# A change to a kernel

A Trainium2 kernel in Tile. Each change is traced through the code before it is run; then its result is given, and at the end why.

## The inputs

From the reference program:

~~~python
kernel_name = 'mk_xattn_seq_d4_seqx_r8_47b00c'
~~~

The reference program's inputs, by name, type and shape:

~~~text
x: float32 [16, 56, 256]
ctx_1024: float32 [16, 1500, 128]
pos_1xS: int32 [1, 56]
mask_BxS2_bk0: bool [16, 1500]
mask_BxS_ik0: int32 [16, 56]
L0_xattn_W_mem: float32 [256, 128]
L0_xattn_W_gate: float32 [256, 512]
L0_xattn_b_gate: float32 [256]
L0_xattn_norm_w: float32 [256]
L1_xattn_ln_q_g: float32 [256]
L1_xattn_ln_q_b: float32 [256]
L1_xattn_Wq: float32 [256, 1024]
L1_xattn_Wkv: float32 [128, 2048]
L1_xattn_Wo: float32 [1024, 256]
L1_xattn_attn_gate: float32 [1]
L1_xattn_ln_ff_g: float32 [256]
L1_xattn_ln_ff_b: float32 [256]
L1_xattn_W1: float32 [256, 1024]
L1_xattn_W2: float32 [1024, 256]
L1_xattn_ff_gate: float32 [1]
L2_xattn_ln_in_w: float32 [256]
L2_xattn_ln_post_attn_w: float32 [256]
L2_xattn_ln_post_cross_w: float32 [256]
L2_xattn_v_qkv: float32 [256, 768]
L2_xattn_l_qkv: float32 [256, 768]
L2_xattn_v_dense: float32 [256, 256]
L2_xattn_l_dense: float32 [256, 256]
L2_xattn_cq_w: float32 [256, 128]
L2_xattn_ckv_w: float32 [128, 256]
L2_xattn_cdense_w: float32 [128, 256]
L2_xattn_v_gate: float32 [256, 688]
L2_xattn_v_up: float32 [256, 688]
L2_xattn_v_down: float32 [688, 256]
L2_xattn_l_gate: float32 [256, 688]
L2_xattn_l_up: float32 [256, 688]
L2_xattn_l_down: float32 [688, 256]
L3_xattn_ln_q_g: float32 [256]
L3_xattn_ln_q_b: float32 [256]
L3_xattn_Wq: float32 [256, 1024]
L3_xattn_Wkv: float32 [128, 2048]
L3_xattn_Wo: float32 [1024, 256]
L3_xattn_attn_gate: float32 [1]
L3_xattn_ln_ff_g: float32 [256]
L3_xattn_ln_ff_b: float32 [256]
L3_xattn_W1: float32 [256, 1024]
L3_xattn_W2: float32 [1024, 256]
L3_xattn_ff_gate: float32 [1]
~~~

## The kernel

This version passes the check below. Parts that the changes do not touch are left out, as marked.

~~~python
from contextlib import ExitStack
from functools import partial
import concourse.bass as bass
import concourse.tile as tile
from concourse import mybir
from concourse.masks import make_identity
from concourse._compat import with_exitstack
F32 = mybir.dt.float32
F32R = mybir.dt.float32r
BF16 = mybir.dt.bfloat16
I32 = mybir.dt.int32
U32 = mybir.dt.uint32
U8 = mybir.dt.uint8
AF = mybir.ActivationFunctionType
ALU = mybir.AluOpType
AX = mybir.AxisListType
PSUM = bass.MemoryType.PSUM
B, N, M = 16, 56, 1500
D, DM = 256, 128
G = 4
NG = B // G
T = G * N
NT = G // 2
TP = 2 * N
NC, CP = 12, 125
NS, SW = 3, 500
VW = 33
KV = NC * 4 * VW + 32
H = 16
R = H * N
FFI = 1024
I2 = 688
NF2 = 6
BIG = 1.0e30
LOWEST = -3.0e38
VEC = {
# ... lines 37 to 45 left out
GATE = {"L1_attn": 0, "L1_ff": 1, "L3_attn": 2, "L3_ff": 3}
@with_exitstack
def tile_kernel(ctx: ExitStack, tc: tile.TileContext, a, layers=4, groups=NG):
    nc = tc.nc
    const = ctx.enter_context(tc.tile_pool(name="const", bufs=1))
    wpool = ctx.enter_context(tc.tile_pool(name="w", bufs=3))
    kpool = ctx.enter_context(tc.tile_pool(name="ctxp", bufs=2))
    mpool = ctx.enter_context(tc.tile_pool(name="mask", bufs=2))
    big = ctx.enter_context(tc.tile_pool(name="big", bufs=2))
    ppool = ctx.enter_context(tc.tile_pool(name="pp", bufs=6))
    ptpool = ctx.enter_context(tc.tile_pool(name="ptp", bufs=4))
    xpool = ctx.enter_context(tc.tile_pool(name="xp", bufs=2))
    tpool = ctx.enter_context(tc.tile_pool(name="tp", bufs=5))
    small = ctx.enter_context(tc.tile_pool(name="small", bufs=12))
    ps_s = ctx.enter_context(tc.tile_pool(name="ps_s", bufs=3, space=PSUM))
    ps_t = ctx.enter_context(tc.tile_pool(name="ps_t", bufs=2, space=PSUM))
    ps_o = ctx.enter_context(tc.tile_pool(name="ps_o", bufs=1, space=PSUM))
    ps_m = ctx.enter_context(tc.tile_pool(name="ps_m", bufs=2, space=PSUM))
    def psum(pool, tag):
        return pool.tile([128, 512], F32, tag=tag, name=tag)
    def mm():
        return psum(ps_m, "mm")
    def turn():
        return psum(ps_t, "t")
    def stat(w):
        return small.tile([128, w], F32, tag="stat", name="stat", padded_shape=[128, 16])
    def few(w):
        return small.tile([128, w], F32, tag="few", name="few", padded_shape=[128, 8])
    def tmp(name):
        return tpool.tile([128, 512], F32, tag="tmp", name=name)
    def load_kt(b):
        kt = kpool.tile([DM, M], F32, tag="kt", name="kt")
        nc.sync.dma_start(kt, a["ctxT"][b])
        return kt
    def load_kv(b):
        kv = kpool.tile([CP, KV], F32, tag="kv", name="kv")[:, : NC * DM].rearrange(
            "p (c d) -> p c d", c=NC
        )
        nc.sync.dma_start(kv, a["ctx"][b])
        return kv
    def load_ctx(b):
        return load_kt(b), load_kv(b)
    def load_mask(b):
        m32 = mpool.tile([128, M // 4], U32, tag="m32", bufs=1, name="m32")
        nc.sync.dma_start(m32, a["mask_k"][b : b + 1, :].to_broadcast([128, M // 4]))
        mb = mpool.tile([128, M], BF16, tag="mb", name="mb")
        nc.gpsimd.tensor_scalar(mb, m32.bitcast(U8), BIG, -BIG, ALU.mult, ALU.add)
        return mb
    def load_w(*parts, tag="w", bufs=None):
        w = wpool.tile([128, 2048], F32, tag=tag, bufs=bufs, name=tag)
        got, at = [], 0
        for src, c, f in parts:
            view = w[:, at : at + c * f].rearrange("p (c f) -> p c f", c=c)
            rows = src.shape[0]
            full = rows // 128
            nc.sync.dma_start(
                view[:, :full, :], src[: full * 128, :].rearrange("(c p) f -> p c f", p=128)
            )
            if rows % 128:
                nc.sync.dma_start(view[: rows % 128, full, :], src[full * 128 :, :])
            got.append(view)
            at += c * f
        return got
    xs = [const.tile([TP, NT, D], F32, name=f"x{gi}") for gi in range(groups)]
    def load_x(gi):
        nc.sync.dma_start(
            xs[gi], a["x"][gi * T : (gi + 1) * T, :].rearrange("(i p) d -> p i d", p=TP)
        )
    ident = const.tile([128, 128], F32, name="ident")
    make_identity(nc, ident)
    sizes = {"hm": 18, "m_pair": 2 * 64, "causal": N, "vecs": 22, "gates": 4, "rope": 33}
    tables = const.tile([128, sum(sizes.values())], F32, name="tables")
    at, views = 0, {}
# ... lines 119 to 125 left out
    l2w = const.tile([128, 768], F32, name="l2w")
    ck, cv = l2w[:, :DM], l2w[:, DM : 2 * DM]
    cd = l2w[:, 2 * DM :].rearrange("p (g d) -> p g d", g=2)
    nml = const.tile([TP, 128], F32, name="nml")
    ones = const.tile([128, 1], F32, name="ones")
    eps5 = const.tile([128, 1], F32, name="eps5")
    eps6 = const.tile([128, 1], F32, name="eps6")
    nc.vector.memset(eps5, 1e-5)
    nc.vector.memset(eps6, 1e-6)
    vm = const.tile([128, B, N], BF16, name="vm")
    nvm = const.tile([128, B, N], BF16, name="nvm")
    rope = const.tile([TP, 32], F32, name="rope")
    def fill_constants():
# ... lines 139 to 144 left out
        tt = ppool.tile([128, M], I32, tag="p", name="tt")
        nc.sync.dma_start(tt[:, : B * N], a["token_types"].to_broadcast([128, B * N]))
        is1 = ppool.tile([128, M], F32, tag="p", name="is1")
# ... lines 148 to 152 left out
        room = ppool.tile([128, M], F32, tag="p", name="room")[:N]
# ... lines 154 to 168 left out
    def scalar_copy(out, in_, scale=1.0):
        nc.scalar.activation(out, in_, AF.Copy, scale=scale)
    def to_T(xn):
        p = mm()
        for c in range(2):
            for i in range(NT):
                nc.tensor.transpose(
                    p[:, c * T + i * TP : c * T + (i + 1) * TP],
                    xn[:, i, c * 128 : (c + 1) * 128],
                    ident[:TP, :TP],
                )
        return p[:, : 2 * T].rearrange("p (c t) -> p c t", c=2)
    def layernorm_T(x, g, b):
# ... lines 182 to 191 left out
        xn = xpool.tile([TP, NT, D], F32, tag="xn", name="xn")
# ... lines 193 to 198 left out
        xT = xpool.tile([128, 2, T], F32, tag="xT", bufs=5, name="xT")
# ... lines 200 to 206 left out
    def rms_rstd(x):
        ss = stat(NT)[:TP]
        sq = xpool.tile([TP, NT, D], F32, tag="xn", name="sq")
        for i in range(NT):
            nc.scalar.activation(sq[:, i, :], x[:, i, :], AF.Square, accum_out=ss[:, i : i + 1])
        rstd = stat(NT)[:TP]
        nc.scalar.activation(rstd, ss, AF.Sqrt, bias=eps6[:TP], scale=1.0 / D)
        nc.vector.reciprocal(rstd, rstd)
        return rstd
    def rmsnorm_T(x, w, gi, masked):
        rstd = rms_rstd(x)
        xn = xpool.tile([TP, NT, D], F32, tag="xn", name="xn")
# ... lines 219 to 224 left out
        if not masked:
            xT = xpool.tile([128, 2, T], F32, tag="xT", bufs=5, name="xT")
# ... lines 227 to 232 left out
        for m in (vm, nvm):
            xT = xpool.tile([128, 2, T], F32, tag="xT", bufs=5, name="xT")
# ... lines 235 to 242 left out
    def attend(qa, rows, kt, kv, mask, ot):
        for g0 in range(0, rows, 256):
            gw = min(256, rows - g0)
            ps = []
            for off in range(g0, g0 + gw, 128):
                n = min(128, g0 + gw - off)
                p = ppool.tile([128, M], F32, tag="p", name="p")
# ... lines 250 to 275 left out
            for c0 in range(0, NC, step):
# ... lines 277 to 285 left out
                pt = ptpool.tile([CP, 512], F32, tag="pt", name="pt")
# ... lines 287 to 297 left out
    def long_tile(name):
        return big.tile([128, 1920], F32, tag="qT", name=name)
    memory_w, halves_of, queries = [], {}, {}
    def pre0(gi):
        x = xs[gi]
        load_x(gi)
        if not gi:
            w = wpool.tile([128, 2048], F32, tag="w", name="w")
# ... lines 306 to 316 left out
        qT = l0[:, 3 * T : 3 * T + 64 * G].rearrange("p (b n) -> p b n", b=G)
# ... lines 318 to 321 left out
    def load_pair(n):
        kvs = []
        for b in (2 * n, 2 * n + 1):
            if n % 3:
                kv = big.tile([128, 2 * R], F32, tag=("ot", "hT")[n % 3 - 1], name="kv_")
                kv = kv[:CP, : NC * DM].rearrange("p (c d) -> p c d", c=NC)
                nc.sync.dma_start(kv, a["ctx"][b])
            else:
                kv = load_kv(b)
            kvs.append(kv)
        halves_of[n] = kvs
    def turn_pair(n):
        kts = [
            kpool.tile([DM, M], F32, tag="kt", name="kt"),
            big.tile([128, 2 * R], F32, tag="qa", name="kt_")[:, :M],
        ]
        kvs = halves_of[n]
        for s in range(NS):
            for i in range(2):
                t = turn()
                for j in range(4):
                    last = nc.tensor.transpose(
                        t[:, j * CP : (j + 1) * CP], kvs[i][:, 4 * s + j, :], ident[:CP, :CP]
                    )
                dst = kts[i][:, s * SW : (s + 1) * SW]
                if (i + s) % 2:
                    nc.vector.tensor_copy(dst, t[:, :SW])
                else:
                    scalar_copy(dst, t[:, :SW])
        halves_of[n] = kts, kvs, last.ins.name
    def first0(gi, state):
        if not gi:
            load_pair(1)
            w = memory_w[0]
            nc.sync.dma_start(w[:, 256:1536], a["L0_w"][:, 256:])
            nc.sync.dma_start(w[:, 1536:1792], a["b_gate"].to_broadcast([128, D]))
            nc.sync.dma_start(w[:, 1792:], a["norm_w"].to_broadcast([128, D]))
            turn_pair(0)
            scores_pair(0)
    def scores_pair(n):
        kts, kvs, turned_at = halves_of[n]
        qT = queries[n * 2 // G]
        b0 = n * 2 % G
        p = ppool.tile([128, M], F32, tag="p", name="p")
        mx = few(NS)
        for s in range(NS):
            sc = psum(ps_s, "sc")
            cols = slice(s * SW, (s + 1) * SW)
            for i in range(2):
                product = nc.tensor.matmul(
                    sc[i * 64 : (i + 1) * 64, :SW], qT[:, b0 + i, :], kts[i][:, cols],
                    start=True, stop=True,
                )
                tc.add_manual_dep(
# ... lines 376 to 378 left out
                    ),
                    reason="products in halves stand together",
                )
            nc.vector.tensor_scalar(
                p[:, cols], sc[:, :SW], 1.0, LOWEST, ALU.mult, ALU.max,
                accum_out=mx[:, s : s + 1],
            )
        nm = few(1)
        nc.vector.tensor_reduce(nm, mx[:, :NS], AX.X, ALU.max, negate=True)
        den = few(1)
        nc.scalar.activation(p, p, AF.Exp, bias=nm, accum_out=den)
        nc.vector.reciprocal(den, den)
        halves_of[n] = kvs, p, den
    def att0(gi, state, then):
        hT, cT = state
        for b0 in range(0, G, 2):
            if b0 + 2 == G:
                then()
            at = (gi * G + b0) // 2
            if at + 2 < B // 2:
                load_pair(at + 2)
            if at + 1 < B // 2:
                turn_pair(at + 1)
                scores_pair(at + 1)
            kvs, p, den = halves_of.pop(at)
            o = psum(ps_o, "o")
            for c0 in range(0, NC, 4):
                t = turn()
                for j in range(4):
                    nc.tensor.transpose(
                        t[:CP, j * 128 : (j + 1) * 128],
                        p[:, (c0 + j) * CP : (c0 + j + 1) * CP], ident,
                    )
                pt = ptpool.tile([CP, 512], F32, tag="pt", name="pt")
                if c0 == 0:
                    nc.vector.tensor_copy(pt, t[:CP])
                else:
                    scalar_copy(pt, t[:CP])
                for j in range(4):
                    c = c0 + j
                    for i in range(2):
                        nc.tensor.matmul(
                            o[i * 64 : (i + 1) * 64, :DM],
                            pt[:, j * 128 + i * 64 : j * 128 + (i + 1) * 64], kvs[i][:, c, :],
                            start=(c == 0), stop=(c == NC - 1), skip_group_check=True,
                        )
            on = mpool.tile([128, 2, T], F32, tag="own", bufs=1, name="on").rearrange(
                "p s t -> p (s t)"
            )[:, :DM]
            nc.vector.tensor_scalar(on, o[:, :DM], den, None, ALU.mult)
            t = turn()
            nc.tensor.transpose(t[:, :128], on, ident)
            scalar_copy(
# ... lines 432 to 436 left out
    def post0(gi, state):
        x = xs[gi]
        hT, cT = state
        w = memory_w[0]
        w_memT = w[:, 256:512]
        w_gateT = w[:, 512:1536].rearrange("p (c f) -> p c f", c=4)
        bg_b, nw_b = w[:TP, 1536:1792], w[:TP, 1792:]
        mp = mm()
        for c in range(2):
            nc.tensor.matmul(
                mp[:, c * T : (c + 1) * T], w_memT[:, c * 128 : (c + 1) * 128], cT,
                start=True, stop=True,
            )
        mT = xpool.tile([128, 2, T], F32, tag="xT", bufs=5, name="mT")
        scalar_copy(mT, mp[:, : 2 * T].rearrange("p (c t) -> p c t", c=2))
        gp = mm()
        for i in range(NT):
            for f in range(4):
                src = hT if f < 2 else mT
                nc.tensor.matmul(
                    gp[:TP, i * D : (i + 1) * D], src[:, f % 2, i * TP : (i + 1) * TP],
                    w_gateT[:, f, :], start=(f == 0), stop=(f == 3),
                )
        gate = xpool.tile([TP, NT, D], F32, tag="xn", name="gate")
        for i in range(NT):
            nc.vector.tensor_add(gate[:, i, :], gp[:TP, i * D : (i + 1) * D], bg_b)
        nc.scalar.activation(gate, gate, AF.Sigmoid)
        np_ = mm()
        for i in range(NT):
            nc.tensor.matmul(
                np_[:TP, i * D : (i + 1) * D], cT[:, i * TP : (i + 1) * TP], w_memT,
                start=True, stop=True,
            )
        nc.vector.tensor_mul(
# ... lines 471 to 474 left out
        for i in range(NT):
            nc.vector.scalar_tensor_tensor(
                x[:, i, :], x[:, i, :], rstd[:, i : i + 1], nw_b, ALU.mult, ALU.mult
            )
    heads_w = {}
    def pre13(name, gi):
        x = xs[gi]
        (wq,) = load_w((a[name + "_Wq"], 2, H * 64))
        xT = layernorm_T(x, name + "_ln_q_g", name + "_ln_q_b")
        qT = long_tile("qT")[:, : 8 * T].rearrange("p (j t) -> p j t", j=8)
        for j0 in range(0, 8, 2):
            p = mm()
            for j in range(2):
                for c in range(2):
                    nc.tensor.matmul(
                        p[:, j * T : (j + 1) * T],
                        wq[:, c, (j0 + j) * 128 : (j0 + j + 1) * 128], xT[:, c, :],
                        start=(c == 0), stop=(c == 1),
                    )
            scalar_copy(
                qT[:, j0 : j0 + 2, :], p[:, : 2 * T].rearrange("p (j t) -> p j t", j=2), 0.125
            )
        return {"qT": qT}
    def absorbed(name, qT, pr):
        wkT = heads_w[name][0]
        tok = slice(pr * TP, (pr + 1) * TP)
        qa = big.tile([128, 2, H, N], F32, tag="qa", name="qa")
        for j0 in range(0, 8, 4):
            halves = [turn() for _ in range(2)]
            for j in range(4):
                for e in range(2):
                    nc.tensor.matmul(
                        halves[e][:, j * TP : (j + 1) * TP],
                        wkT[e * 64 : (e + 1) * 64, j0 + j, :],
                        qT[e * 64 : (e + 1) * 64, j0 + j, tok],
                        start=True, stop=True,
                    )
            for e in range(2):
                for b in range(2):
                    src = halves[e][:, : 4 * TP].rearrange("p (j b n) -> p b j n", b=2, n=N)[:, b]
                    dst = qa[:, b].rearrange("p (j e) n -> p e j n", e=2)[:, e, j0 : j0 + 4]
                    if b:
                        nc.vector.tensor_copy(dst, src)
                    else:
                        scalar_copy(dst, src)
        return qa
    def att13(name, gi, state, then):
        qT = state["qT"]
        wv = heads_w[name][1][:, 0, :]
        oT = big.tile([128, 8, T], F32, tag="hT", bufs=2, name="oT")
        qa = state["qa"]
        for pr in range(NT):
            tok = slice(pr * TP, (pr + 1) * TP)
            ot = big.tile([128, 2, H, N], F32, tag="ot", name="ot")
            for b in range(2):
                bi = gi * G + pr * 2 + b
                if b:
                    if pr + 1 < NT:
                        after = absorbed(name, qT, pr + 1)
                    else:
                        then()
                attend(
                    qa[:, b].rearrange("p h n -> p (h n)"), R, *load_ctx(bi), load_mask(bi),
                    ot[:, b].rearrange("p h n -> p (h n)"),
                )
            for j0 in range(0, 8, 4):
                p = turn()
                for j in range(4):
                    for e in range(2):
                        h = 2 * (j0 + j) + e
                        nc.tensor.matmul(
                            p[e * 64 : (e + 1) * 64, j * TP : (j + 1) * TP],
                            wv[:, h * 64 : (h + 1) * 64], ot[:, :, h, :],
                            start=True, stop=True,
                        )
                scalar_copy(
                    oT[:, j0 : j0 + 4, tok], p[:, : 4 * TP].rearrange("p (j t) -> p j t", j=4)
                )
            qa = after
        state["oT"] = oT
    def first13(name, gi, state):
        if name not in heads_w:
            heads_w[name] = load_w(
                (a[name + "_WkT"], 8, DM), (a[name + "_Wv"], 1, H * 64), tag="wl", bufs=1
            )
        state["qa"] = absorbed(name, state["qT"], 0)
    def post13(name, gi, state):
        x = xs[gi]
        oT = state["oT"]
        gc = GATE[name + "_attn"]
        (wo,) = load_w((a[name + "_Wo"], 8, D))
        p = mm()
        for i in range(NT):
            for j in range(8):
                nc.tensor.matmul(
                    p[:TP, i * D : (i + 1) * D], oT[:, j, i * TP : (i + 1) * TP], wo[:, j, :],
                    start=(j == 0), stop=(j == 7),
                )
        xf = x.rearrange("p i d -> p (i d)")
        nc.vector.scalar_tensor_tensor(
            xf, p[:TP, : NT * D], gates[:TP, gc : gc + 1], xf, ALU.mult, ALU.add
        )
        (w1,) = load_w((a[name + "_W1"], 2, FFI))
        xT = layernorm_T(x, name + "_ln_ff_g", name + "_ln_ff_b")
        hT = big.tile([128, 8, T], F32, tag="hT", bufs=2, name="hT")
        for j0 in range(0, 8, 2):
            p = mm()
            for j in range(2):
                for c in range(2):
                    nc.tensor.matmul(
                        p[:, j * T : (j + 1) * T],
                        w1[:, c, (j0 + j) * 128 : (j0 + j + 1) * 128], xT[:, c, :],
                        start=(c == 0), stop=(c == 1),
                    )
            nc.scalar.activation(
                hT[:, j0 : j0 + 2, :], p[:, : 2 * T].rearrange("p (j t) -> p j t", j=2), AF.Gelu
            )
        (w2,) = load_w((a[name + "_W2"], 8, D))
        p = mm()
        for i in range(NT):
            for j in range(8):
                nc.tensor.matmul(
                    p[:TP, i * D : (i + 1) * D], hT[:, j, i * TP : (i + 1) * TP], w2[:, j, :],
                    start=(j == 0), stop=(j == 7),
                )
        nc.vector.scalar_tensor_tensor(
            xf, p[:TP, : NT * D], gates[:TP, gc + 1 : gc + 2], xf, ALU.mult, ALU.add
        )
    def self_attention(qT, kT, vb, b, cT):
        tok = slice(b * N, (b + 1) * N)
        sp = mm()
        for c in range(2):
            qblk = tmp("qblk")[:, : 8 * N].rearrange("p (h n) -> p h n", h=8)
            nc.vector.tensor_tensor(
                qblk, qT[:, c, tok].unsqueeze(1).to_broadcast([128, 8, N]),
                m_self.unsqueeze(2).to_broadcast([128, 8, N]), ALU.mult,
            )
            for j in range(4):
                at = (c * 4 + j) * N
                nc.tensor.matmul(
                    sp[:TP, at : at + N],
                    qblk[:, 2 * j : 2 * j + 2, :].rearrange("p h n -> p (h n)"),
                    kT[:, c, tok], start=True, stop=True,
                )
        s = tmp("s")[:TP, : 8 * N].rearrange("p (j k) -> p j k", j=8)
        nc.vector.tensor_tensor(
            s, sp[:TP, : 8 * N].rearrange("p (j k) -> p j k", j=8),
            causal.unsqueeze(1).to_broadcast([TP, 8, N]), ALU.add,
        )
        mx = stat(8)[:TP]
        nc.vector.tensor_reduce(mx, s, AX.X, ALU.max)
        nc.vector.tensor_tensor(s, s, mx.unsqueeze(2).to_broadcast([TP, 8, N]), ALU.subtract)
        nc.scalar.activation(s, s, AF.Exp)
        den = stat(8)[:TP]
        nc.vector.tensor_reduce(den, s, AX.X, ALU.add)
        nc.vector.reciprocal(den, den)
        nc.vector.tensor_tensor(s, s, den.unsqueeze(2).to_broadcast([TP, 8, N]), ALU.mult)
        for c in range(2):
            t = mm()
            for j in range(4):
                nc.tensor.transpose(
                    t[:N, j * TP : (j + 1) * TP], s[:, c * 4 + j, :], ident[:TP, :TP]
                )
            pt = tmp("pts")[:N, : 8 * N]
            scalar_copy(pt, t[:N, : 8 * N])
            o = mm()
            for j in range(4):
                nc.tensor.matmul(
                    o[j * 32 : (j + 1) * 32, :TP],
                    vb[:, c * 128 + j * 32 : c * 128 + (j + 1) * 32],
                    pt[:, j * TP : (j + 1) * TP], start=True, stop=True,
                )
            own = tmp("own")[:, :TP].rearrange("p (h n) -> p h n", h=2)
            nc.vector.tensor_tensor(
                own, o[:, :TP].rearrange("p (h n) -> p h n", h=2),
                m_two.unsqueeze(2).to_broadcast([128, 2, N]), ALU.mult,
            )
            nc.vector.tensor_add(cT[:, c, tok], own[:, 0], own[:, 1])
    def pre2(gi):
# ... lines 654 to 656 left out
        wql, ld = load_w((a["L2_l_qkv"], 2, 3 * D), (a["L2_l_dense"], 2, D))
        (cqw,) = load_w((a["L2_cq_w4"], 2, 4 * DM))
        xe = rmsnorm_T(x, "L2_ln_in_w", gi, True)
        experts = [(xe[0], wqv, 0), (xe[0], wqv, 1), (xe[1], wql, 0), (xe[1], wql, 1)]
        l2 = long_tile("l2")
        qkT = l2[:, : 4 * T].rearrange("p (c t) -> p c t", c=4)
        for i in range(NT):
            p = mm()
            for n, (xT, w, c) in enumerate(experts):
                nc.tensor.matmul(
                    p[:TP, :512], xT[:, c, i * TP : (i + 1) * TP], w[:, c, 0:512],
# ... lines 668 to 673 left out
            def tabl(lo, hi):
                return rope[:, lo:hi].unsqueeze(1).to_broadcast([TP, 32, hi - lo])
            nc.vector.tensor_tensor(qk, pv, tabl(0, 16), ALU.mult)
            nc.vector.tensor_tensor(qr[:, :, 0:8], pv[:, :, 8:16], tabl(16, 24), ALU.mult)
            nc.vector.tensor_tensor(qr[:, :, 8:16], pv[:, :, 0:8], tabl(24, 32), ALU.mult)
            nc.vector.tensor_add(qk, qk, qr)
            flat = qk.rearrange("p h d -> p (h d)")
            t = mm()
            for c in range(4):
                nc.tensor.transpose(
# ... lines 684 to 689 left out
        for b0 in range(0, G, 2):
            p = mm()
            for b in range(2):
                tok = slice((b0 + b) * N, (b0 + b + 1) * N)
                for n, (xT, w, c) in enumerate(experts):
                    nc.tensor.matmul(
                        p[:N, b * D : (b + 1) * D], xT[:, c, tok], w[:, c, 512:768],
# ... lines 697 to 699 left out
        cT = xpool.tile([128, 2, T], F32, tag="xT", bufs=5, name="cT")
        for b in range(G):
            self_attention(qkT[:, 0:2, :], qkT[:, 2:4, :], v[:, b, :], b, cT)
        ce = l2[:, : 4 * T].rearrange("p (n c t) -> p n c t", n=2, c=2)
        for n, m in enumerate((vm, nvm)):
            mrow = m[:, gi * G : (gi + 1) * G, :].rearrange("p b n -> p (b n)")
            nc.vector.tensor_tensor(
                ce[:, n], cT, mrow.unsqueeze(1).to_broadcast([128, 2, T]), ALU.mult
            )
        p = mm()
        for i in range(NT):
            for n in range(2):
# ... lines 712 to 716 left out
        nc.vector.tensor_add(xf, xf, p[:TP, : NT * D])
        xT = rmsnorm_T(x, "L2_ln_post_cross_w", gi, False)
        cq = l2[:, 4 * T : 8 * T].rearrange("p (g t) -> p g t", g=4)
        for g0 in range(0, 4, 2):
            p = mm()
            for g in range(2):
                for c in range(2):
                    nc.tensor.matmul(
                        p[:, g * T : (g + 1) * T], cqw[:, c, (g0 + g) * DM : (g0 + g + 1) * DM],
                        xT[:, c, :], start=(c == 0), stop=(c == 1),
                    )
            pv = p[:, : 2 * T].rearrange("p (g t) -> p g t", g=2)
            dst = cq[:, g0 : g0 + 2, :]
            scalar_copy(dst.bitcast(F32R), pv, 8.0 ** -0.5)
            nc.vector.scalar_tensor_tensor(
                dst[64:].bitcast(F32R), pv[64:], 8.0 ** -0.5, dst[64:], ALU.mult, ALU.subtract
            )
        return {"cq": cq, "ccT": l2[:, : 2 * T].rearrange("p (g t) -> p g t", g=2)}
    cross = {}
    def keys_values(b, state):
        made = {}
        state["made"][b % G] = made
        kt = load_kt(b)
        kh, kl = (big.tile([128, 2 * R], F32, tag="qa", name=n)[:, :M] for n in ("kh", "kl"))
        made["k"] = kh, kl
        vc = kpool.tile([CP, KV], F32, tag="kv", name="vc")
        made["v"] = vc
        vcs = vc[:, : NC * 4 * VW].rearrange("p (c g d) -> p c g d", c=NC, g=4)
        nc.gpsimd.memset(vcs[:, :, :, 32:33], 1.0)
        nc.gpsimd.memset(vc[:, NC * 4 * VW :], 0.0)
        qs = mpool.tile([128, 4, 4, N], F32, tag="mb", name="qs")
        made["q"] = qs
        cq = state["cq"][:, :, b % G * N : (b % G + 1) * N]
        nc.gpsimd.tensor_tensor(
            qs.bitcast(F32R), cq.unsqueeze(2).to_broadcast([128, 4, 4, N]),
            m_four.unsqueeze(1).unsqueeze(3).to_broadcast([128, 4, 4, N]), ALU.mult,
        )
        for s in range(NS):
            p = turn()
            cols = slice(s * SW, (s + 1) * SW)
            nc.tensor.matmul(p[:, :SW], ck, kt[:, cols], start=True, stop=True)
            scalar_copy(kh[:, cols].bitcast(F32R), p[:, :SW])
            nc.vector.tensor_tensor(
                kl[:, cols].bitcast(F32R), p[:, :SW], kh[:, cols], ALU.subtract
            )
            yield
        for c0 in range(0, NC, 4):
            p = turn()
            for c in range(c0, c0 + 4):
                nc.tensor.matmul(
                    p[:CP, (c - c0) * DM : (c - c0 + 1) * DM], kt[:, c * CP : (c + 1) * CP],
                    cv, start=True, stop=True,
                )
            scalar_copy(
                vcs[:, c0 : c0 + 4, :, 0:32],
                p[:CP, : 4 * DM].rearrange("p (c g d) -> p c g d", c=4, g=4),
            )
            yield
    def made_of(n):
        gi, at = divmod(n, 2 * G)
        return cross[gi]["made"][at // 2]
    def ask(n):
        made = made_of(n)
        k4s = made.setdefault("k4", {})
        for g in (n % 2 * 2, n % 2 * 2 + 1):
            k4s[g] = ppool.tile([128, M], F32, tag="p", name="k4")
            for i in range(4):
                nc.sync.dma_start(
                    k4s[g][i * 32 : (i + 1) * 32], made["k"][i % 2][g * 32 : (g + 1) * 32]
                )
    def maxima(n):
        made = made_of(n)
        mx = small.tile([TP, 4, NS], F32, tag="mx", bufs=2, name="mx")
        for k in range(4):
            g, e = n % 2 * 2 + k // 2, k % 2
            q = made["q"][:, g, 2 * e : 2 * e + 2, :].rearrange("p h n -> p (h n)").bitcast(F32R)
            for s in range(NS):
                cols = slice(s * SW, (s + 1) * SW)
                sc = psum(ps_s, "sc")
                nc.tensor.matmul(
                    sc[:TP, :SW], q, made["k4"][g][:, cols].bitcast(F32R), start=True, stop=True
                )
                nc.vector.tensor_scalar(
                    sc[:TP, :SW], sc[:TP, :SW], 1.0, LOWEST, ALU.mult, ALU.max,
                    accum_out=mx[:, k, s : s + 1],
                )
                yield
        nm = few(4)[:TP]
        nc.vector.tensor_reduce(nm, mx, AX.X, ALU.max, negate=True)
        nc.vector.tensor_copy(nml[:, 0:4].bitcast(F32R), nm)
        nc.vector.tensor_tensor(nml[:, 4:8].bitcast(F32R), nm, nml[:, 0:4], ALU.subtract)
        t = turn()
        nc.tensor.transpose(t[:, :TP], nml, ident[:TP, :TP])
        if "room" not in made:
            made["room"] = big.tile([128, 2 * R], F32, tag="ot", name="cross")
        sh = made["room"][:, n % 2 * 4 * TP : (n % 2 + 1) * 4 * TP].rearrange(
            "p (k q) -> p k q", k=4
        )
        nc.vector.tensor_tensor(
            sh.bitcast(F32R), t[:, :TP].unsqueeze(1).to_broadcast([128, 4, TP]),
            m_block.unsqueeze(2).to_broadcast([128, 4, TP]), ALU.mult,
        )
        made.setdefault("sh", {})[n % 2] = sh
        yield
    def weights(n, r):
        made = made_of(n)
        sh = made["sh"][n % 2]
        pts = []
        for i in range(2):
            g = n % 2 * 2 + i
            q = made["q"][:, g].rearrange("p h n -> p (h n)").bitcast(F32R)
            t = turn()
            nc.tensor.matmul(
                t[:CP, : 2 * T].rearrange("p (j q) -> p j q", j=2),
                ones.bitcast(F32R).to_broadcast([128, CP]),
                sh[:, 2 * i : 2 * i + 2].rearrange("p e q -> p (e q)").unsqueeze(1)
                .to_broadcast([128, 2, T]).bitcast(F32R),
                start=True, stop=False, skip_group_check=True,
            )
            for j in range(2):
                c = 2 * r + j
                nc.tensor.matmul(
                    t[:CP, j * T : (j + 1) * T],
                    made["k4"][g][:, c * CP : (c + 1) * CP].bitcast(F32R), q,
                    start=False, stop=True, skip_group_check=True,
                )
            pt = ptpool.tile([CP, 512], F32, tag="pt", name="pt")
            nc.scalar.activation(pt[:, : 2 * T], t[:CP, : 2 * T], AF.Exp)
            pts.append(pt)
        return pts
    def sums(n, r, pts, o, last):
        made = made_of(n)
        half = n % 2
        for j in range(2):
            c = 2 * r + j
            for i in range(2):
                at = (c * 4 + 2 * half + i) * VW
                av = nc.tensor.matmul(
                    o[i * 64 : (i + 1) * 64, half * T : (half + 1) * T],
                    made["v"][:, at : at + 64], pts[i][:, j * T : (j + 1) * T],
                    start=(c == 0), stop=(c == NC - 1), skip_group_check=True,
                )
                if c == 0 and half:
                    tc.add_manual_dep(
                        av.ins, last[i],
                        mybir.DependencyInfo(
                            mybir.DependencyClass.NoSync, mybir.DependencyReason.DATA
                        ),
                        reason="groups of sums in a bank",
                    )
                last[i] = av.ins.name
    def cross_own(o, out):
        own = mpool.tile([128, 2 * T], F32, tag="own", bufs=1, name="own")
        scalar_copy(own, o[:, : 2 * T])
        t = turn()
        for k in range(4):
            nc.tensor.transpose(
                t[:TP, k * 128 : (k + 1) * 128], own[:, k * TP : (k + 1) * TP], ident
            )
        rden = few(8)[:TP].rearrange("p (g e i) -> p g e i", g=2, e=2)
        nc.vector.reciprocal(
            rden, t[:TP].rearrange("p (g e i d) -> p g e i d", g=2, e=2, i=2)[:, :, :, :, 32]
        )
        rd = ptpool.tile([CP, 512], F32, tag="pt", name="rd")[:TP].rearrange(
            "p (g e i d) -> p g e i d", g=2, e=2, i=2
        )
        for e in range(2):
            nc.vector.tensor_tensor(
                rd[:, :, e], m_pair[:, e].unsqueeze(1).unsqueeze(1).to_broadcast([TP, 2, 2, 64]),
                rden[:, :, e].unsqueeze(3).to_broadcast([TP, 2, 2, 64]), ALU.mult,
            )
        r = turn()
        for k in range(4):
            nc.tensor.transpose(
                r[:, k * TP : (k + 1) * TP],
                rd[:, k // 2, k % 2].rearrange("p i d -> p (i d)"), ident[:TP, :TP],
            )
        nc.vector.tensor_tensor(own, own, r[:, : 2 * T], ALU.mult)
        ownv = own.rearrange("p (g e q) -> p g e q", g=2, e=2)
        nc.vector.tensor_add(ownv[:, :, 0], ownv[:, :, 0], ownv[:, :, 1])
        nc.vector.tensor_add(out, ownv[:, :, 0, :N], ownv[:, :, 0, N:])
    def first2(gi, state):
        cross[gi] = state
        state["made"] = {}
        for _ in keys_values(gi * G, state):
            pass
    def att2(gi, state, then):
        x = xs[gi]
        xf = x.rearrange("p i d -> p (i d)")
        ccT = state["ccT"]
        start, end = gi * 2 * G, groups * 2 * G
        if not gi:
            ask(0)
            ask(1)
            for _ in maxima(0):
                pass
        ready = cross.pop("ready", None)
        for n in range(start, start + 2 * G):
            b, half = divmod(n - start, 2)
            if not half:
                o = psum(ps_o, "o")
                last = [None, None]
                making = keys_values(gi * G + b + 1, state) if b + 1 < G else iter(())
                if b + 1 == G:
                    then()
            looking = maxima(n + 1) if n + 1 < end else iter(())
            if ready is None:
                ready = weights(n, 0)
            for r in range(NC // 2):
                pts = ready
                if r == NC // 2 - 1:
                    for _ in looking:
                        pass
                    ready = weights(n + 1, 0) if n + 1 < end else None
                else:
                    ready = weights(n, r + 1)
                if not half:
                    next(making, None)
                if r == 3 and n + 2 < end:
                    ask(n + 2)
                for _ in range(3):
                    next(looking, None)
                sums(n, r, pts, o, last)
            if half:
                cross_own(o, ccT[:, :, b * N : (b + 1) * N])
        cross["ready"] = ready
        p = turn()
        for i in range(NT):
            for g in range(2):
                nc.tensor.matmul(
                    p[:TP, i * D : (i + 1) * D], ccT[:, g, i * TP : (i + 1) * TP], cd[:, g, :],
                    start=(g == 0), stop=(g == 1),
                )
        nc.vector.tensor_add(xf, xf, p[:TP, : NT * D])
    def post2(gi, state):
        x = xs[gi]
        xf = x.rearrange("p i d -> p (i d)")
        xe = rmsnorm_T(x, "L2_ln_post_attn_w", gi, True)
        hs, downs = [], []
        for n, e in enumerate("vl"):
            (wg,) = load_w((a[f"L2_{e}_gate"], 2, I2))
            (wu,) = load_w((a[f"L2_{e}_up"], 2, I2))
            hT = big.tile([128, 8, T], F32, tag="hT", bufs=2, name="h2T")
            for f in range(NF2):
                cols = slice(f * 128, min(I2, (f + 1) * 128))
                w = cols.stop - cols.start
                p = mm()
                for k, wt in enumerate((wg, wu)):
                    for c in range(2):
                        nc.tensor.matmul(
                            p[:w, k * T : (k + 1) * T], wt[:, c, cols], xe[n][:, c, :],
                            start=(c == 0), stop=(c == 1),
                        )
                nc.scalar.activation(hT[:w, f, :], p[:w, :T], AF.Silu)
                nc.vector.tensor_tensor(hT[:w, f, :], p[:w, T : 2 * T], hT[:w, f, :], ALU.mult)
            hs.append(hT)
            downs.append(load_w((a[f"L2_{e}_down"], NF2, D))[0])
        p = mm()
        for i in range(NT):
            for n in range(2):
# ... lines 977 to 990 left out
    def first(k):
        if k < len(items):
            items[k][1](items[k][4], states[k])
# ... lines 994 to 1026 left out
def layout(i):
# ... lines 1028 to 1030 left out
    out = {
        "x": i["x"].reshape(B * N, D),
        "ctx": c.reshape(B, NC, CP, DM).transpose(0, 2, 1, 3),
        "ctxT": c.transpose(0, 2, 1),
        "mask_k": np.ascontiguousarray(i["mask_BxS2_bk0"]).view(np.uint32),
# ... lines 1036 to 1039 left out
        "L0_w": np.concatenate(
            [
                i["L0_xattn_W_mem"].reshape(2, 128, DM).transpose(1, 0, 2).reshape(128, 2 * DM),
                i["L0_xattn_W_mem"].T,
                i["L0_xattn_W_gate"].T.reshape(4, 128, D).transpose(1, 0, 2).reshape(128, 4 * D),
# ... lines 1045 to 1075 left out
def kernel(**inputs):
    import concourse.bacc as _bacc
    import concourse.tile as _tile
    from concourse.bass_utils import run_bass_kernel_spmd as _run
    nc = _bacc.Bacc("TRN2", target_bir_lowering=False, num_devices=1)
    arrays, args = {}, {}
    for name, v in layout(inputs).items():
        arrays[f"in_{name}"] = v
        args[name] = nc.dram_tensor(
            f"in_{name}", v.shape, mybir.dt.from_np(v.dtype), kind="ExternalInput"
        ).ap()
    args["out"] = nc.dram_tensor("out_x", (B * N, D), F32, kind="ExternalOutput").ap()
# ... lines 1088 to 1092 left out
~~~

## The check

Each version is built for the chip and then run in the instruction-level simulator with its race detector on. The run must end, and the outputs must be finite and agree with the reference within bounds. A version can fail by a data race, a semaphore race, a deadlock, NaN or inf, wrong values, a read of memory that it has not written, or a refusal by the build. The simulator fills memory that was never written with NaN and refuses most reads of bytes that still belong to an earlier tile. Tile gives a tile its slot at its first write; tiles of one tag take their slots in the order in which the code first writes them, while other ready work may be reordered; a deadlock over slots is found when the kernel is built. The race detector takes semaphore waits and drains, with what follows from them, as order. Queue order serves between TensorE's matmuls and transposes, except in the row-tile case below; on another engine it does not order a compute instruction's write after an earlier compute instruction's read, whatever the distance. It also counts as data races, when nothing orders them, two engines on one PSUM bank and 32-partition quadrant, reads included; two matmuls from different row tiles of one tiling mode into one bank and quadrant; and two Pool instructions in which different Q7 cores both read or both write the same 16 partitions, the cores being counted from each operand's start partition. A wait on an engine's compute instruction covers its earlier compute instructions. Most reads of SBUF or PSUM bytes last written under another tensor's name are refused, padding included.

## Change 1, to the kernel above

~~~diff
--- before.py
+++ after.py
@@ -495,12 +495,12 @@
                 qT[:, j0 : j0 + 2, :], p[:, : 2 * T].rearrange("p (j t) -> p j t", j=2), 0.125
             )
         return {"qT": qT}
-    def absorbed(name, qT, pr):
+    def absorbed(name, qT, pr, bank=turn):
         wkT = heads_w[name][0]
         tok = slice(pr * TP, (pr + 1) * TP)
         qa = big.tile([128, 2, H, N], F32, tag="qa", name="qa")
         for j0 in range(0, 8, 4):
-            halves = [turn() for _ in range(2)]
+            halves = [bank() for _ in range(2)]
             for j in range(4):
                 for e in range(2):
                     nc.tensor.matmul(
@@ -557,7 +557,7 @@
             heads_w[name] = load_w(
                 (a[name + "_WkT"], 8, DM), (a[name + "_Wv"], 1, H * 64), tag="wl", bufs=1
             )
-        state["qa"] = absorbed(name, state["qT"], 0)
+        state["qa"] = absorbed(name, state["qT"], 0, mm if "bank" in cross else turn)
     def post13(name, gi, state):
         x = xs[gi]
         oT = state["oT"]
@@ -733,10 +733,18 @@
             )
         return {"cq": cq, "ccT": l2[:, : 2 * T].rearrange("p (g t) -> p g t", g=2)}
     cross = {}
+    NR = NC // 2
     def keys_values(b, state):
         made = {}
         state["made"][b % G] = made
+        bank = (lambda: cross["bank"]) if b else turn
         kt = load_kt(b)
+        kd = kpool.tile([DM, M], F32, tag="kt", name="kd")
+        ktv, kdv = (k.rearrange("p (h j) -> p h j", h=2) for k in (kt, kd))
+        nc.gpsimd.tensor_copy(kdv[:, :, :CP], ktv[:, :, :CP])
+        nc.gpsimd.tensor_tensor(
+            kdv[:, :, CP:], ktv[:, :, CP:], ktv[:, :, : M // 2 - CP], ALU.subtract
+        )
         kh, kl = (big.tile([128, 2 * R], F32, tag="qa", name=n)[:, :M] for n in ("kh", "kl"))
         made["k"] = kh, kl
         vc = kpool.tile([CP, KV], F32, tag="kv", name="vc")
@@ -752,16 +760,16 @@
             m_four.unsqueeze(1).unsqueeze(3).to_broadcast([128, 4, 4, N]), ALU.mult,
         )
         for s in range(NS):
-            p = turn()
+            p = bank()
             cols = slice(s * SW, (s + 1) * SW)
-            nc.tensor.matmul(p[:, :SW], ck, kt[:, cols], start=True, stop=True)
+            nc.tensor.matmul(p[:, :SW], ck, kd[:, cols], start=True, stop=True)
             scalar_copy(kh[:, cols].bitcast(F32R), p[:, :SW])
             nc.vector.tensor_tensor(
                 kl[:, cols].bitcast(F32R), p[:, :SW], kh[:, cols], ALU.subtract
             )
             yield
         for c0 in range(0, NC, 4):
-            p = turn()
+            p = bank()
             for c in range(c0, c0 + 4):
                 nc.tensor.matmul(
                     p[:CP, (c - c0) * DM : (c - c0 + 1) * DM], kt[:, c * CP : (c + 1) * CP],
@@ -786,26 +794,26 @@
                 )
     def maxima(n):
         made = made_of(n)
-        mx = small.tile([TP, 4, NS], F32, tag="mx", bufs=2, name="mx")
-        for k in range(4):
-            g, e = n % 2 * 2 + k // 2, k % 2
-            q = made["q"][:, g, 2 * e : 2 * e + 2, :].rearrange("p h n -> p (h n)").bitcast(F32R)
-            for s in range(NS):
-                cols = slice(s * SW, (s + 1) * SW)
-                sc = psum(ps_s, "sc")
-                nc.tensor.matmul(
-                    sc[:TP, :SW], q, made["k4"][g][:, cols].bitcast(F32R), start=True, stop=True
-                )
-                nc.vector.tensor_scalar(
-                    sc[:TP, :SW], sc[:TP, :SW], 1.0, LOWEST, ALU.mult, ALU.max,
-                    accum_out=mx[:, k, s : s + 1],
-                )
+        mx = small.tile([TP, 4, NR], F32, tag="mx", bufs=2, name="mx")
+        for r in range(NR):
+            for i, bank in enumerate(cross["scores"]):
+                sc = bank[:TP, :SW].rearrange("p (e k) -> p e k", e=2)
+                g = n % 2 * 2 + i
+                k = made["k4"][g].rearrange("p (h r k) -> p r h k", h=2, r=NR)[:, r]
+                for e in range(2):
+                    nc.tensor.matmul(
+                        sc[:, e].rearrange("p (h k) -> p h k", h=2),
+                        made["q"][:, g, 2 * e : 2 * e + 2, :].rearrange("p h n -> p (h n)")
+                        .bitcast(F32R),
+                        k.bitcast(F32R), start=(r + e == 0), stop=True, skip_group_check=True,
+                    )
+                nc.vector.tensor_reduce(mx[:, 2 * i : 2 * i + 2, r], sc, AX.X, ALU.max)
                 yield
         nm = few(4)[:TP]
         nc.vector.tensor_reduce(nm, mx, AX.X, ALU.max, negate=True)
         nc.vector.tensor_copy(nml[:, 0:4].bitcast(F32R), nm)
         nc.vector.tensor_tensor(nml[:, 4:8].bitcast(F32R), nm, nml[:, 0:4], ALU.subtract)
-        t = turn()
+        t = cross["bank"]
         nc.tensor.transpose(t[:, :TP], nml, ident[:TP, :TP])
         if "room" not in made:
             made["room"] = big.tile([128, 2 * R], F32, tag="ot", name="cross")
@@ -820,40 +828,38 @@
         yield
     def weights(n, r):
         made = made_of(n)
-        sh = made["sh"][n % 2]
         pts = []
-        for i in range(2):
-            g = n % 2 * 2 + i
-            q = made["q"][:, g].rearrange("p h n -> p (h n)").bitcast(F32R)
-            t = turn()
-            nc.tensor.matmul(
-                t[:CP, : 2 * T].rearrange("p (j q) -> p j q", j=2),
-                ones.bitcast(F32R).to_broadcast([128, CP]),
-                sh[:, 2 * i : 2 * i + 2].rearrange("p e q -> p (e q)").unsqueeze(1)
-                .to_broadcast([128, 2, T]).bitcast(F32R),
-                start=True, stop=False, skip_group_check=True,
-            )
-            for j in range(2):
-                c = 2 * r + j
+        for h, bank in enumerate(cross["turned"]):
+            t = bank[:CP, : 2 * T]
+            if r == 0:
                 nc.tensor.matmul(
-                    t[:CP, j * T : (j + 1) * T],
-                    made["k4"][g][:, c * CP : (c + 1) * CP].bitcast(F32R), q,
+                    t, ones.bitcast(F32R).to_broadcast([128, CP]),
+                    made["sh"][n % 2].rearrange("p k q -> p (k q)").bitcast(F32R),
+                    start=True, stop=True, skip_group_check=True,
+                )
+            c = h * NR + r
+            for i in range(2):
+                g = n % 2 * 2 + i
+                nc.tensor.matmul(
+                    t[:, i * T : (i + 1) * T],
+                    made["k4"][g][:, c * CP : (c + 1) * CP].bitcast(F32R),
+                    made["q"][:, g].rearrange("p h n -> p (h n)").bitcast(F32R),
                     start=False, stop=True, skip_group_check=True,
                 )
             pt = ptpool.tile([CP, 512], F32, tag="pt", name="pt")
-            nc.scalar.activation(pt[:, : 2 * T], t[:CP, : 2 * T], AF.Exp)
+            nc.scalar.activation(pt[:, : 2 * T], t, AF.Exp)
             pts.append(pt)
         return pts
     def sums(n, r, pts, o, last):
         made = made_of(n)
         half = n % 2
-        for j in range(2):
-            c = 2 * r + j
+        for h in range(2):
+            c = h * NR + r
             for i in range(2):
                 at = (c * 4 + 2 * half + i) * VW
                 av = nc.tensor.matmul(
                     o[i * 64 : (i + 1) * 64, half * T : (half + 1) * T],
-                    made["v"][:, at : at + 64], pts[i][:, j * T : (j + 1) * T],
+                    made["v"][:, at : at + 64], pts[h][:, i * T : (i + 1) * T],
                     start=(c == 0), stop=(c == NC - 1), skip_group_check=True,
                 )
                 if c == 0 and half:
@@ -868,7 +874,7 @@
     def cross_own(o, out):
         own = mpool.tile([128, 2 * T], F32, tag="own", bufs=1, name="own")
         scalar_copy(own, o[:, : 2 * T])
-        t = turn()
+        t = cross["bank"]
         for k in range(4):
             nc.tensor.transpose(
                 t[:TP, k * 128 : (k + 1) * 128], own[:, k * TP : (k + 1) * TP], ident
@@ -885,7 +891,7 @@
                 rd[:, :, e], m_pair[:, e].unsqueeze(1).unsqueeze(1).to_broadcast([TP, 2, 2, 64]),
                 rden[:, :, e].unsqueeze(3).to_broadcast([TP, 2, 2, 64]), ALU.mult,
             )
-        r = turn()
+        r = cross["bank"]
         for k in range(4):
             nc.tensor.transpose(
                 r[:, k * TP : (k + 1) * TP],
@@ -906,6 +912,8 @@
         ccT = state["ccT"]
         start, end = gi * 2 * G, groups * 2 * G
         if not gi:
+            *scores, cross["bank"] = (psum(ps_s, "sc") for _ in range(3))
+            cross["scores"], cross["turned"] = scores, [turn() for _ in range(2)]
             ask(0)
             ask(1)
             for _ in maxima(0):
@@ -922,9 +930,9 @@
             looking = maxima(n + 1) if n + 1 < end else iter(())
             if ready is None:
                 ready = weights(n, 0)
-            for r in range(NC // 2):
+            for r in range(NR):
                 pts = ready
-                if r == NC // 2 - 1:
+                if r == NR - 1:
                     for _ in looking:
                         pass
                     ready = weights(n + 1, 0) if n + 1 < end else None
@@ -940,7 +948,7 @@
             if half:
                 cross_own(o, ccT[:, :, b * N : (b + 1) * N])
         cross["ready"] = ready
-        p = turn()
+        p = cross["bank"]
         for i in range(NT):
             for g in range(2):
                 nc.tensor.matmul(
~~~

### Trace

1. The hunks, in order.
   - `absorbed` gains `bank=turn` and takes its two halves from `bank()`.
   - `first13` passes `mm` once `"bank" in cross`.
   - `NR = 6` is added.
   - `keys_values` gains a `kd` tile (tag "kt", 2 slots) filled by two Pool instructions. Its score keys come from `kd`, and its PSUM comes from `cross["bank"]` except for batch 0.
   - `maxima` accumulates into two fixed banks `cross["scores"]`. `mx` becomes [112, 4, 6], and the reduction becomes a `tensor_reduce`.
   - `weights` accumulates into two fixed banks `cross["turned"]`, with the shift added only at `r == 0`.
   - `sums` uses chunk `c = h*6 + r`.
   - `cross_own`, the transpose of `nml` and the last product of `att2` use `cross["bank"]`.
   - `att2(0)` takes all three "sc" slots and both "t" slots.

2. `kd`: are the differences right? The views split 1500 columns as 2 x 750. `kdv[:, :, :CP]` copies columns 0..124 of each half. `kdv[:, :, CP:]` is 625 wide, minus `ktv[:, :, : M // 2 - CP]`, also 625. So column j holds key j minus key j-125, and every one of the 1500 columns is written. Projection by `ck` is linear, so summing chunks 0..r of a half gives the true keys of chunk r. The values still use `kt`. The Pool operands are all SBUF and start at partition 0, so each core keeps its own 16 partitions from one instruction to the next. The two writes are disjoint.

3. `maxima` by hand. `sc` is [112, 2, 250]. `k` for r is [128, 2, 125], with columns r*125 and 750 + r*125. The output is [112, 2, 125], 250 columns for each e, 500 in all and within one bank.
   - r=0, e=0: `start` is true and clears the bits of the bank over four quadrants; 112 rounds up to 128.
   - r=0, e=1: `start` is false and its columns' bits are clear, so it overwrites.
   - r=3: both e add.
   - r=5: both add, giving chunks 5 and 11.

   The Trainium skill's PSUM page gives exactly this idiom: the flag only on the first matmul issued in the bank, with later groups in disjoint columns.

4. Could e=1 be issued ahead of e=0 at r=0? The clear would then land after its data. Both matmuls read the same `made["q"]` and the same `k4[g]`. Both write the same bank of one tile, where Tile keeps two TensorE instructions in queue order, and e=0 is written first. `sums` has a manual edge for its second half of columns, which remains.

5. The reader between rounds: `tensor_reduce(mx[:, 2*i:2*i+2, r], sc, ...)` reads [112, 2, 250] into [112, 2]. The next round's matmuls overlap its input, so they wait for it. All 24 values of `mx` are written before `nm` is reduced. There is one PSUM input, and VectorE may read it. A synchronised read of a partial sum inside a group is allowed by the skill's PSUM page. The dropped in-place PSUM write took no needed ordering away.

6. `weights`. At r=0 the ones product covers 448 columns with `start=True`. `sh` flattens as k*112 + q with k = 2i+e, which is i*224 + e*112 + q, matching the columns of `q` for group i. Then chunk h*6 adds. At r=1 the add leaves shift plus chunk h*6+1, and at r=5 chunks 5 and 11 stand. Is Exp finished before the next addition? Exp reads the whole [125, 448] of the same tile and the next matmuls overlap it, so a wait is generated. At the next n the bank is restarted, after the r=5 Exp. The shift is thus never added twice.

7. `sums`: r=0 takes chunks 0 and 6; r=5 takes 5 and 11. `start` falls on c=0, which comes first, and `stop` on c=11, which comes last. `pts[h][:, i*T : (i+1)*T]` matches the new layout. The second half's clear follows `last[i]`, so the first half is complete by then.

8. One shared bank: does any holder lose data? In `cross_own`, `t` is needed only by `reciprocal`, and `r` overwrites it afterwards; `rd` depends on `rden`. In `keys_values`, `kh` and `kl` read the bank before the `yield`, and the next writer is held by them. In `maxima`, `sh` reads before its `yield`. All these matmuls have at least 112 contraction rows, so no half-height row tiles meet in the bank.

9. Slots of "t" and "sc": from `maxima(0)` to the end of the last `att2` all five are held. Does printed code ask for another in that span? `keys_values(0)` uses `turn` but runs in `first2(0)`, before the tiles are made. Batches 1 to 15 use the bank. `pre2`, `self_attention`, `post2`, `post13` and `pre13` use `mm` in their printed lines. The next layer's `first13` is redirected to `mm`, whose two slots cover its two halves. The left-out parts of `pre2`, the norms and `post2` are unseen.

10. Slots of "kt": `kt` and `kd` fill both. Their readers are all written inside the same `keys_values`, ahead of the next batch's pair, so the next load merely waits. The writes of `kl` wait on the old "qa" tiles, whose `k4` copies come from `ask(2b+1)`, written during the preceding batch. The six "p" slots hold n, n+1 and n+2 as before.

11. Crossing from L1: if `first2(0)` ran inside the last `att13`'s `then()`, the live `qa` would hold up `kl`, both "t" slots would stay taken, and `attend`'s load would wait for "kt". The driver lines and part of `attend` are left out. The earlier version would also have had `kl` waiting on `qa` with both "t" slots held, so such a placement would very likely have stopped it already. This remains a residual doubt.

12. The odd inner run of 125 as an F32R moving operand is new; before, the runs were 500, 224 and 112. The Trainium skill does not say whether float32r needs an even run. Total columns are 250, below 512, and the alignment is 4 bytes.

13. Accuracy: six fp32 additions with the high and low parts of keys and queries retained give an error far below what Exp would show. The maxima use the same running sums in substance, so exponents stay near or below zero.

14. Weighing: no certain fault was found. The riskiest new access is the e=1 product without `start`, closed by the e=0 clear and the queue order in step 4. Remaining doubts are the unseen driver and the odd float32r run. The forecast is a pass.

Verdict before the run: it passes the check (chance of passing: 73 in 100).

### Result

The version deadlocked.

~~~text
DeadlockException: Deadlock detected!
Tile wl_14092 (needed by I-14093, InstDMACopy from kernel.py::101) is waiting for a slot of tag 'wl' (without tag= or offset=, a tile's tag is its name) of pool 'w' (bufs=1); all of that tag's slots are held by wl_1186.
Tile w_7830 (needed by I-7831, InstDMACopy from kernel.py::101) is waiting for a slot of tag 'w' (without tag= or offset=, a tile's tag is its name) of pool 'w' (bufs=3); all of that tag's slots are held by w_7743, w_7763, w_7810.
Tile kt_7393 (needed by I-7394, InstDMACopy from kernel.py::78) is waiting for a slot of tag 'kt' (without tag= or offset=, a tile's tag is its name) of pool 'ctxp' (bufs=2); all of that tag's slots are held by kd_7353, kt_7351.
Tile qs_8271 (needed by I-8272, InstTensorTensor from kernel.py::758) is waiting for a slot of tag 'mb' of pool 'mask' (bufs=2); all of that tag's slots are held by mb_7399, qs_7361.
Tile m32_14887 (needed by I-14888, InstDMACopy from kernel.py::90) is waiting for a slot of tag 'm32' (without tag= or offset=, a tile's tag is its name) of pool 'mask' (bufs=1); all of that tag's slots are held by m32_14528.
Tile kl_7357 (needed by I-7366, InstTensorTensor from kernel.py::767) is waiting for a slot of tag 'qa' of pool 'big' (bufs=2); all of that tag's slots are held by kh_7356, qa_6641.
Tile vc_8268 (needed by I-8269, InstMemset from kernel.py::753) is waiting for a slot of tag 'kv' of pool 'ctxp' (bufs=2); all of that tag's slots are held by kv_7395, vc_7358.
Tile t_7371 (needed by I-7372, InstMatmult from kernel.py::765) is waiting for a slot of tag 't' (without tag= or offset=, a tile's tag is its name) of pool 'ps_t' (bufs=2); all of that tag's slots are held by t_7363, t_7367.
If the tiles on a line above must be live at the same time, raise bufs= for their tag or give some of them another tag.
  line 1096, in kernel: with _tile.TileContext(nc) as tc:
~~~

## Trying a fix

Step 11 found this cycle: kd_7353 and kt_7351 block kt_7393, qa_6641 blocks kl_7357, and t_7363 and t_7367 block t_7371, so kd_7353 keeps its slot. The differences need a home outside tag "kt"; the tile of `kl` offers one.

~~~diff
--- before.py
+++ after.py
@@ -740,11 +740,10 @@
         bank = (lambda: cross["bank"]) if b else turn
         kt = load_kt(b)
-        kd = kpool.tile([DM, M], F32, tag="kt", name="kd")
-        ktv, kdv = (k.rearrange("p (h j) -> p h j", h=2) for k in (kt, kd))
+        kh, kl = (big.tile([128, 2 * R], F32, tag="qa", name=n)[:, :M] for n in ("kh", "kl"))
+        ktv, kdv = (k.rearrange("p (h j) -> p h j", h=2) for k in (kt, kl))
         nc.gpsimd.tensor_copy(kdv[:, :, :CP], ktv[:, :, :CP])
         nc.gpsimd.tensor_tensor(
             kdv[:, :, CP:], ktv[:, :, CP:], ktv[:, :, : M // 2 - CP], ALU.subtract
         )
-        kh, kl = (big.tile([128, 2 * R], F32, tag="qa", name=n)[:, :M] for n in ("kh", "kl"))
         made["k"] = kh, kl
         vc = kpool.tile([CP, KV], F32, tag="kv", name="vc")
@@ -763,5 +762,5 @@
             p = bank()
             cols = slice(s * SW, (s + 1) * SW)
-            nc.tensor.matmul(p[:, :SW], ck, kd[:, cols], start=True, stop=True)
+            nc.tensor.matmul(p[:, :SW], ck, kl[:, cols], start=True, stop=True)
             scalar_copy(kh[:, cols].bitcast(F32R), p[:, :SW])
             nc.vector.tensor_tensor(
~~~

`keys_values` now needs one "kt" slot, leaving the other for the attend that frees qa_6641. `kl` takes the free "qa" slot first and `kh` waits instead. Each product reads its 500 columns of `kl` before the low part, which depends on that product, overwrites them. No tile is added. Remaining risks are the left-out lines under the five held PSUM tiles and the float32r runs of 125; a pass is likelier than not. Chance of passing: 76 in 100.

The patched version was refused by the build.

~~~text
DOES NOT COMPILE: (Matmult: I-8198)Source Kernel "kernel:"File "kernel.py",line 803 [INTERNAL_ERROR] [NCC_IXCG864] ISA check failed
 6# 0x00005582304BC59B in bin/walrus_driver
[cut]
~~~

### A second try, on top of the first

The first fault is gone: slots are granted throughout, and a fault it hid shows. The message, cut at its end, has codegen refuse Matmult I-8198 at line 803, the product of `maxima`. It names no rule. That product is the change's one new float32r shape: its moving keys `[128, 2, 125]`, steps 750 and 1, have inner runs of 125. The former runs were 500, 224 and 112, so the odd run, doubted in step 12, is the likely cause. A repair must keep running sums but supply even runs. Differencing over 250 columns instead gives each round one contiguous run of 250, starting at `250 * r`. The chunks of a round become `2 * r + h`; `weights` and `sums` must follow. The stationary width of 125 in `weights` passed before.

~~~diff
--- before.py
+++ after.py
@@ -741,8 +741,7 @@
         kt = load_kt(b)
         kh, kl = (big.tile([128, 2 * R], F32, tag="qa", name=n)[:, :M] for n in ("kh", "kl"))
-        ktv, kdv = (k.rearrange("p (h j) -> p h j", h=2) for k in (kt, kl))
-        nc.gpsimd.tensor_copy(kdv[:, :, :CP], ktv[:, :, :CP])
+        nc.gpsimd.tensor_copy(kl[:, : 2 * CP], kt[:, : 2 * CP])
         nc.gpsimd.tensor_tensor(
-            kdv[:, :, CP:], ktv[:, :, CP:], ktv[:, :, : M // 2 - CP], ALU.subtract
+            kl[:, 2 * CP :], kt[:, 2 * CP :], kt[:, : M - 2 * CP], ALU.subtract
         )
         made["k"] = kh, kl
@@ -799,8 +798,8 @@
                 sc = bank[:TP, :SW].rearrange("p (e k) -> p e k", e=2)
                 g = n % 2 * 2 + i
-                k = made["k4"][g].rearrange("p (h r k) -> p r h k", h=2, r=NR)[:, r]
+                k = made["k4"][g][:, 2 * r * CP : 2 * (r + 1) * CP]
                 for e in range(2):
                     nc.tensor.matmul(
-                        sc[:, e].rearrange("p (h k) -> p h k", h=2),
+                        sc[:, e],
                         made["q"][:, g, 2 * e : 2 * e + 2, :].rearrange("p h n -> p (h n)")
                         .bitcast(F32R),
@@ -837,5 +836,5 @@
                     start=True, stop=True, skip_group_check=True,
                 )
-            c = h * NR + r
+            c = 2 * r + h
             for i in range(2):
                 g = n % 2 * 2 + i
@@ -854,5 +853,5 @@
         half = n % 2
         for h in range(2):
-            c = h * NR + r
+            c = 2 * r + h
             for i in range(2):
                 at = (c * 4 + 2 * half + i) * VW
~~~

Every float32r moving run is now even: 250, 224 or 448. Column j holds key j minus key j-250, so bank h sums chunks h, h+2 up to h+10, and `sums` pairs each result with values of chunk `2 * r + h`; c=0 is still first and c=11 last. No tile or instruction is added. The unnamed build rule and the first complete run, with races and accuracy untested, remain the risk; a pass is likelier. Chance of passing: 77 in 100.

The patched version passed the check.

The run confirms that both refusals are gone and that races and values pass; the patched version was not run on a chip. The patch cures both faults and keeps the running sums. It gives up chunk pairs half a row apart, and the differences now wait for a "qa" slot. That the last `attend` of L1 can read its queries to the end while `kh` waits and both "t" slots are held rests on left-out lines of `attend`; only the run bears it out. Whether the odd run or the two-run pattern broke the build rule is not separated. "the change's one new float32r shape" is false: the `ones` product's flat 448 is new too. In "500, 224 and 112", 112 was a stationary width.

## Why change 1 failed

The rule that decides the deadlock is the checker's: tiles of one tag take slots in the order in which the code first writes them, and a tile gives its slot back only after its last use. Before the change, `keys_values(0)` took one "kt" slot of two. The last attend of L1 could load into the other and form its score products, which freed its queries' "qa" slot and let the early work go on.

The second fault is a refusal by code generation, at the ISA check of the build. It rejected the `maxima` product with two inner runs of 125 on its moving operand, and accepted the same product with one contiguous run of 250. The message gives no rule; the runs show only that the one form is refused and the other built.

On a chip. The build stops while the instructions are being ordered, so no program exists and nothing reaches a chip.

The trace in hindsight. Step 11 described the ring, including "`attend`'s load would wait for "kt"", then dismissed it: "such a placement would very likely have stopped it already". That was not checked against slot counts: the earlier version left attend a "kt" slot.

Step 10 was false for batch 0: "the next load merely waits" looked only at the next batch's pair, and its account of `kl` waiting on `k4` copies does not cover an `absorbed` tile.

The printed code pointed to the order, though the driver lines that join its parts are left out: `att13` calls `then()` just before its last `attend(... *load_ctx(bi) ...)`, and `first(k)` starts an item's `first` function. Counting `kt`, `kd` and attend's `kt` against `bufs=2` would have exposed the ring.

Step 12 rightly singled out the new float32r access that the build later refused. Its "before, the runs were 500, 224 and 112" was false for moving operands, whose runs were 500 and 224. Step 14 listed both doubts, the driver and the odd run, yet called the product without `start` the riskiest access. Two open doubts that could each stop the build did not support 73 in 100. In the patched version the chunk pairing differs from the one that steps 3, 6 and 7 recount, but the order of the sums that they rely on is kept.

To carry over. When a change takes a further slot of a tag inside work that `then()` starts ahead of an unfinished stage, count that stage's next tile of the tag too, and check whether the early work can release its slots without that stage finishing. Where a change gives a float32r matmul a new access pattern, prefer contiguous runs of even length like those that already build.
